# A change to a kernel

A Trainium2 kernel in raw Bass. Each change is traced through the code before it is run; then its result is given, and at the end why.

## The inputs

From the reference program:

~~~python
kernel_name = 'mk_seq_postln_d1_jaxref_r4_920df3'
_drawn_inputs = setup_inputs
def setup_inputs(seed: int=0):
    np.random.seed(seed)
    _w = jnp.asarray
    def _L0_attn_setup():
        import jax, jax.numpy as jnp
        import numpy as np
        B, T, C, H = (2, 512, 256, 16)
        HS = C // H
        def _rope_cos_sin(t, hs):
            pos = jnp.arange(t, dtype=jnp.float32)[:, None]
            i = jnp.arange(1, hs // 2 + 1, dtype=jnp.float32)[None]
            theta = 1.0 / 10000.0 ** (2.0 * (i - 1.0) / hs)
            ang = pos * theta
            return (jnp.cos(ang), jnp.sin(ang))
        def _apply_rope(u, cos, sin):
            u2 = u.reshape(*u.shape[:-1], HS // 2, 2)
            x0, x1 = (u2[..., 0], u2[..., 1])
            c = cos[None, None]
            s = sin[None, None]
            r0 = x0 * c - x1 * s
            r1 = x0 * s + x1 * c
            return jnp.stack([r0, r1], axis=-1).reshape(u.shape)
        key = jax.random.key(seed)
        ks = jax.random.split(key, 5)
        return {'x': jax.random.normal(ks[0], (B, T, C), dtype=jnp.float32), 'W_qkv': jax.random.normal(ks[1], (C, 3 * C), dtype=jnp.float32) * 0.02, 'b_qkv': jax.random.normal(ks[2], (3 * C,), dtype=jnp.float32) * 0.02, 'W_proj': jax.random.normal(ks[3], (C, C), dtype=jnp.float32) * 0.02, 'b_proj': jax.random.normal(ks[4], (C,), dtype=jnp.float32) * 0.02}
    _L0_attn_in = _L0_attn_setup()
    def _L0_ffn_setup():
        import jax, jax.numpy as jnp
        import numpy as np
        B, S, D = (4, 512, 256)
        E = 8
        DFF = 1024
        CAP_FACTOR = 1.25
        key = jax.random.key(seed)
        ks = jax.random.split(key, 4)
        std_gate = float(np.sqrt(0.1 / D))
        inputs = jax.random.normal(ks[0], (B, S, D), dtype=jnp.float32)
        gate_w = jax.random.normal(ks[1], (E, D), dtype=jnp.float32) * std_gate
        w1 = jax.random.normal(ks[2], (E, D, DFF), dtype=jnp.float32) * (1.0 / np.sqrt(D))
        b1 = jnp.zeros((E, DFF), dtype=jnp.float32)
        w2 = jax.random.normal(ks[3], (E, DFF, D), dtype=jnp.float32) * (1.0 / np.sqrt(DFF))
        b2 = jnp.zeros((E, D), dtype=jnp.float32)
        return {'inputs': inputs, 'gate_w': gate_w, 'w1': w1, 'b1': b1, 'w2': w2, 'b2': b2}
    _L0_ffn_in = _L0_ffn_setup()
    _d = {'L0_attn_x': _L0_attn_in['x'], 'L0_attn_W_qkv': _L0_attn_in['W_qkv'], 'L0_attn_b_qkv': _L0_attn_in['b_qkv'], 'L0_attn_W_proj': _L0_attn_in['W_proj'], 'L0_attn_b_proj': _L0_attn_in['b_proj'], 'L0_ffn_gate_w': _L0_ffn_in['gate_w'], 'L0_ffn_w1': _L0_ffn_in['w1'], 'L0_ffn_b1': _L0_ffn_in['b1'], 'L0_ffn_w2': _L0_ffn_in['w2'], 'L0_ffn_b2': _L0_ffn_in['b2']}
    _x0 = _d['L0_attn_x']
    _d['L0_attn_x'] = jax.random.normal(jax.random.fold_in(jax.random.key(seed), 1), (2, 2048, 256), dtype=_x0.dtype)
    del _x0
    return _d
def setup_inputs(seed=0):
    import zlib
    import numpy as np
    out = dict(_drawn_inputs(seed))
    spreads = {'L0_ffn_b1': (0.0, 0.569), 'L0_ffn_b2': (0.0, 0.406)}
    factors = {'L0_attn_W_qkv': 6.14, 'L0_attn_b_qkv': 4.281, 'L0_attn_W_proj': 3.342}
    for name, (base, spread) in spreads.items():
        noise = np.random.default_rng([zlib.crc32(name.encode()), seed]).standard_normal(out[name].shape)
        drawn = base * np.exp(spread * noise) if base else spread * noise
        out[name] = jnp.asarray(drawn.astype(out[name].dtype))
    for name, factor in factors.items():
        out[name] = (out[name] * factor).astype(out[name].dtype)
    return out
~~~

## The kernel

This version passes the check below. Parts that the changes do not touch are left out, as marked.

~~~python
import math
from contextlib import ExitStack
import numpy as np
import concourse.bass as bass
from concourse import mybir
F32 = mybir.dt.float32
BF16 = mybir.dt.bfloat16
F32R = mybir.dt.float32r
U32 = mybir.dt.uint32
ALU = mybir.AluOpType
ACT = mybir.ActivationFunctionType
AX = mybir.AxisListType
P = 128
B, T, C, H = 2, 2048, 256, 16
HS = C // H
KT = C // P
E, DFF = 8, 1024
CAP = math.ceil(1.25 * B * T / E)
CHUNK = 512
NCH = T // CHUNK
TPC = CHUNK // P
# ... lines 22 to 33 stand in the diff
LOWEST = -3.0e38
def in_register(engine, value):
    return value if isinstance(value, int) else engine.to_reg(value)
def project_qkv(nc, x, wqk, wv, bqk, bv2, rope_cos, rope_sin, ident, no_rows, pieces_d, v_d, slots_d):
    with ExitStack() as ctx:
        def sb(name, shape, dt=F32):
            return ctx.enter_context(nc.sbuf_tensor(name, shape, dt))
        def ps(name, shape, dt=F32):
            return ctx.enter_context(nc.psum_tensor(name, shape, dt))
        def sem(name):
            return ctx.enter_context(nc.semaphore(name))
        wqk_s = sb("wqk_s", [P, KT, 2 * C])
        wv_s = sb("wv_s", [P, KT, C])
        bqk_s = sb("bqk_s", [P, QKG])
        bv_s = sb("bv_s", [P, 2, C])
        cos_s = sb("cos_s", [P, T])
        sin_s = sb("sin_s", [P, T])
        id_s = sb("p1_id", [P, P])
        xin = [sb(f"xin{i}", [P, TPC, C]) for i in range(2)]
        xT = [sb(f"xT{i}", [P, KT, CHUNK]) for i in range(2)]
        raw = [sb(f"raw{i}", [P, QKG, CHUNK]) for i in range(2)]
# ... lines 55 to 63 stand in the diff
        psV = ps("psV", [P, TPC, C])
        id_loaded = sem("id_loaded")
        wqk_loaded = sem("wqk_loaded")
        wv_loaded = sem("wv_loaded")
        rope_loaded = [sem(f"rope_loaded_{part}") for part in ("first", "rest")]
# ... lines 69 to 74 left out
        rotated = sem("rotated")
        rot_scaled = sem("rot_scaled")
# ... lines 77 to 84 stand in the diff
        slots_filled = sem("slots_filled")
        pieces_stored = [sem(f"pieces_stored{i}") for i in range(2)]
        v_stored = [sem(f"v_stored{i}") for i in range(2)]
        primed = (*pieces_stored, raw_ready, v_ready, xT_ready, *v_stored, *x_turned)
        block = ctx.enter_context(nc.Block())
        @block.sync
# ... lines 91 to 96 stand in the diff
                sp.dma_start(xin[c % 2][:], x[b, c]).then_inc(x_loaded[c % 2], 16)
            def store(b, c):
                done = (NCH * b + c + 1)
# ... lines 100 to 108 stand in the diff
            sp.dma_start(bqk_s[:], bqk).then_inc(wqk_loaded, 16)
            for part, cols in enumerate((slice(0, CHUNK), slice(CHUNK, T))):
                sp.dma_start(cos_s[:, cols], rope_cos[:, cols]).then_inc(rope_loaded[part], 16)
                sp.dma_start(sin_s[:, cols], rope_sin[:, cols]).then_inc(rope_loaded[part], 16)
# ... lines 113 to 129 left out
            for i in range(2):
                sp.wait_ge(pieces_stored[i], 1 + 16 * NPIECE * B * NCH // 2)
                sp.wait_ge(v_stored[i], 1 + 16 * B * NCH // 2)
        @block.tensor
        def _(pe):
# ... lines 135 to 144 left out
            def project_qk(b, c):
                i, n = c % 2, NCH * b + c
                pe.wait_ge(xT_ready, 1 + KT * (n + 1))
                pe.wait_ge(raw_ready, 1 + QKG * n)
# ... lines 149 to 175 left out
            batch(B - 1, True)
        @block.scalar
        def _(act):
            def turn(b, c):
                i = c % 2
                act.wait_ge(x_turned[i], 1 + 2 * b + c // 2 + 1)
                for kt in range(KT):
# ... lines 183 to 188 stand in the diff
            def cut_hi(b, c, g):
                i, n = c % 2, NCH * b + c
                if g == 0:
# ... lines 192 to 201 stand in the diff
                    for g in range(QKG):
                        if g + 1 < QKG:
                            evacuate(b, c, g + 1)
                        elif c + 1 < NCH:
                            turn(b, c + 1)
# ... lines 207 to 215 stand in the diff
                batch(b, False)
            batch(B - 1, True)
        @block.vector
        def _(dve):
            for i in range(2):
                nc.vector.memset(vt[i][:], 1.0).then_inc(ones_set, 1)
            dve.wait_ge(ones_set, 2)
            dve.wait_ge(wv_loaded, 32)
            swap = [r ^ 1 for r in range(32)]
            def rope(b, c, g):
                i, n, cols = c % 2, NCH * b + c, slice(c * CHUNK, (c + 1) * CHUNK)
                done = QKG * n + g + 1
                raws = in_register(dve, 1 + done)
# ... lines 229 to 236 stand in the diff
                dve.wait_ge(cos_scaled, done)
# ... lines 238 to 249 stand in the diff
                        rope(b, c, g)
                    dve.wait_ge(v_stored[c % 2], 1 + 16 * (2 * b + c // 2))
                    for half in range(2):
                        dve.wait_ge(v_projected, 2 * (NCH * b + c) + half + 1)
                        tiles = slice(2 * half, 2 * half + 2)
                        nc.vector.tensor_tensor(vt[c % 2][:, tiles, :, 0:HS],
# ... lines 256 to 263 stand in the diff
                i, n, cols = c % 2, NCH * b + c, slice(c * CHUNK, (c + 1) * CHUNK)
                done = in_register(pool, 1 + QKG * n + g + 1)
                pool.wait_ge(rope_loaded[min(c, 1)], 32)
                pool.wait_ge(raw_ready, done)
                nc.gpsimd.tensor_tensor(xcos[i][:, g, :], raw[i][:, g, :], cos_s[:, cols],
# ... lines 269 to 276 stand in the diff
                    pool.wait_ge(pieces_stored[c % 2], 1 + 16 * NPIECE * (2 * b + c // 2))
                    for g in range(QKG):
# ... lines 279 to 281 left out
                    for g in range(QKG - 2, QKG):
                        cut_low(b, c, g)
ORDER = range(NCH - 1, -1, -1)
STEPS = [(c, kb, max(0, kb * P - c * CHUNK)) for c in ORDER for kb in range(TPC * (c + 1))]
NSTEP = len(STEPS)
LAST = [max(n for n, s in enumerate(STEPS) if s[0] == c) for c in range(NCH)]
DIAG = [n for n, (c, kb, _) in enumerate(STEPS) if kb >= TPC * c]
NQT = T // P
# ... lines 290 to 298 stand in the diff
    steps = range(FIRST_MAX, END_MAX)
    width = [CHUNK - STEPS[n][2] for n in steps]
    total, jobs = sum(width), [w for *_, w, _ in MAXJOBS]
    plan, m, seen, early = {}, EARLY, 0, sum(jobs[:EARLY])
    for n, w in zip(steps, width):
        seen += w
        start = m
        while m < NMAX and sum(jobs[:m + 1]) - early <= seen / total * (sum(jobs) - early) + 1e-6:
            m += 1
        plan[n] = range(start, m)
    assert m == NMAX
    return plan
PLAN = max_plan()
# ... lines 312 to 341 stand in the diff
        scores_ready = [sem(f"scores_ready{p}") for p in range(2)]
        exp_done = [sem(f"exp_done{p}") for p in range(2)]
        masked = sem("masked")
        pv_done = [sem(f"pv_done{i}") for i in range(2)]
        o_copied = sem("o_copied")
        o_stored = [sem(f"o_stored{i}") for i in range(2)]
# ... lines 348 to 356 stand in the diff
        def _(sp):
            for semaphore in primed:
                sp.sem_inc(semaphore, 1)
# ... lines 360 to 376 stand in the diff
                sp.wait_ge(o_copied, copied)
                sp.dma_start(o_d[NCH * b + c, g], o_s[c % 2][:]).then_inc(o_stored[c % 2], 16)
            def unit(u, b, g, i, ahead, two_ahead):
                for c in ORDER:
                    if c == 1 and ahead:
                        sp.wait_ge(ring_read, NRING * (u + 2))
                        load_max(1 - i)
                    store_o(u, b, g, c)
                    if two_ahead:
                        load_chunk(two_ahead[0], two_ahead[1], i, c)
# ... lines 387 to 397 stand in the diff
            with sp.Fori(0, half) as k:
# ... lines 399 to 401 left out
            with sp.Fori(0, half - 1) as k:
                for i in range(2):
                    unit(2 * k + NG + i, 1, 2 * k + i, i, True, (1, 2 * k + 2 + i))
            unit(UNITS - 2, B - 1, NG - 2, 0, True, None)
            unit(UNITS - 1, B - 1, NG - 1, 1, False, None)
            for i in range(2):
                sp.wait_ge(o_stored[i], 1 + 16 * UNITS * NCH // 2)
        @block.tensor
        def _(pe):
            def score_step(u, i, n, after=()):
                c, kb, off = STEPS[n]
# ... lines 413 to 422 stand in the diff
                        after[p]()
            def pv_step(u, i, n):
                c, kb, off = STEPS[n]
                for p in range(2):
                    pe.wait_ge(exp_done[p], NSTEP * u + n + 1)
                if n in DIAG:
                    pe.wait_ge(masked, len(DIAG) * u + DIAG.index(n) + 1)
                if kb == 0:
                    pe.wait_ge(o_copied, 1 + NCH * u + NCH - 1 - c)
                for j in range(HPU):
                    last = nc.tensor.matmul(out_p[j * VW:(j + 1) * VW, off:CHUNK],
                                            v_s[i][:, kb, j * VW:(j + 1) * VW], probs[n % 2][:, j, off:CHUNK],
                                            start=(kb == 0), stop=(n == LAST[c]))
                last.then_inc(pv_done[n % 2], 1)
            def max_job(u, i, m):
# ... lines 438 to 458 stand in the diff
                    max_job(u, i, m)
            def unit(u, i, uses, ahead):
                for n in range(1, NSTEP):
                    if ahead and n == TURN_AT:
                        turn_maxima(u + 1)
                    if ahead == 2 and n in EARLY_PLAN:
                        unit_, i_, uses_, jobs = u + 2, i, uses[0] + 1, EARLY_PLAN[n]
                    else:
                        unit_, i_, uses_, jobs = u + 1, 1 - i, uses[1], PLAN[n] if ahead and n in PLAN else range(0)
                    score_step(u, i, n, (lambda: maxima(unit_, i_, uses_, jobs[0:1]),
                                         lambda: maxima(unit_, i_, uses_, jobs[1:3])))
                    if n == 1:
                        pe.wait_ge(v_loaded[i], 16 * uses[0])
                    pv_step(u, i, n - 1)
                    maxima(unit_, i_, uses_, jobs[3:])
# ... lines 474 to 488 stand in the diff
                unit(2 * k + 1, 1, (k + 1, k + 2), 2)
# ... lines 490 to 492 left out
        def _(act):
            def exp_step(u, n):
                off = STEPS[n][2]
                for p in range(2):
                    act.wait_ge(scores_ready[p], NSTEP * u + n + 1)
                    if p == 0:
                        act.wait_ge(pv_done[n % 2], 1 + (NSTEP // 2) * u + n // 2)
                    nc.scalar.activation(probs[n % 2][:, 2 * p:2 * p + 2, off:CHUNK], scores[p][:, :, off:CHUNK],
                                         ACT.Exp, scale=SCALE).then_inc(exp_done[p], 1)
            def copy_o(u, c):
                n = LAST[c]
                act.wait_ge(pv_done[n % 2], 1 + (NSTEP // 2) * u + n // 2 + 1)
                act.wait_ge(o_stored[c % 2], 1 + 16 * (2 * u + (NCH - 1 - c) // 2))
                nc.scalar.activation(o_s[c % 2][:], out_p[:], ACT.Copy).then_inc(o_copied, 1)
# ... lines 507 to 518 left out
            unit(UNITS - 1, False)
# ... lines 520 to 526 stand in the diff
                qt, t, j, w, diag = MAXJOBS[m]
                out = part_max[:, qt, j, t:t + 1]
                if diag:
                    full = in_register(dve, NRING * u + m + 1)
                    read = in_register(dve, NRING * u + m - 3)
                    dve.wait_ge(const_loaded, 32)
                    dve.wait_ge(ring_full, full)
                    if not (isinstance(u, int) and u == 0 and m < 4):
                        dve.wait_ge(ring_read, read)
                    nc.vector.tensor_tensor_reduce(out=scratch[:, j, 0:w], in0=ring[m % 3][:, 0:w],
                                                   in1=mask_s[:, CHUNK - w:CHUNK], scale=1.0, scalar=LOWEST,
                                                   op0=ALU.add, op1=ALU.max, accum_out=out).then_inc(ring_read, 1)
                else:
                    dve.wait_ge(ring_full, NRING * u + m + 1)
# ... lines 541 to 563 stand in the diff
            with dve.Fori(1, UNITS) as u:
                for m in range(NMAX):
                    read_max(u, m)
# ... lines 567 to 574 stand in the diff
                    done = in_register(pool, NSTEP * u + n + 1)
                    pool.wait_ge(const_loaded, 32)
                    for p in range(2):
                        pool.wait_ge(exp_done[p], done)
                    block_ = probs[n % 2][:, :, off:off + P]
                    nc.gpsimd.affine_select(out=block_, in_=block_, compare_op=ALU.is_ge, fill=0.0, base=0,
                                            pattern=[[0, HPU], [1, P]], channel_multiplier=-1).then_inc(masked, 1)
RW = C + 4
# ... lines 583 to 585 left out
NBLK = CAP // P
FT = DFF // P
assert CAP == NBLK * P
def project_and_gate(nc, x, o_d, wproj, bproj, gate, ident, before, ones, prefer, slot_base, tok0, slots_d, out_d,
                     w_whole, w_first):
    with ExitStack() as ctx:
        def sb(name, shape, dt=F32):
            return ctx.enter_context(nc.sbuf_tensor(name, shape, dt))
        def ps(name, shape, dt=F32):
            return ctx.enter_context(nc.psum_tensor(name, shape, dt))
        def sem(name):
            return ctx.enter_context(nc.semaphore(name))
# ... lines 598 to 600 left out
        id_s = sb("p3_id", [P, P])
        before_s = sb("before_s", [P, P], BF16)
        ones_s = sb("ones_s", [P, P], BF16)
# ... lines 604 to 624 left out
        rows = [sb(f"rows{i}", [P, TPC, RW]) for i in range(2)]
# ... lines 626 to 688 left out
        def _(sp):
            for semaphore in primed:
                sp.sem_inc(semaphore, 1)
            def load(n, i):
                sp.dma_start(o_s[i][:], o_d[n]).then_inc(loaded[i], 16)
                sp.dma_start(x_s[i][:], x[n]).then_inc(loaded[i], 16)
            def load_two_ahead(n, i):
                turned, summed = in_register(sp, TPC * (n + 1)), in_register(sp, n + 1)
                sp.wait_ge(w_loaded, 16 * (n_w - 1))
                sp.wait_ge(o_turned, turned)
                sp.wait_ge(xb_ready, summed)
                load(n + 2, i)
            def store(n, i):
                done = in_register(sp, 1 + TPC * (n + 1))
                sp.wait_ge(w_loaded, 16 * (n_w - 1))
                sp.wait_ge(plain_ready, done)
# ... lines 705 to 814 left out
        def _(act):
            act.wait_ge(w_loaded, 16 * (n_w - 1))
            act.wait_ge(set_up, 2)
            def copy_yT(n, t):
                act.wait_ge(y_turned, TPC * n + t + 1)
                nc.scalar.activation(yT[t % 2][:], psB[:], ACT.Copy).then_inc(yT_ready, 1)
# ... lines 821 to 825 left out
            def copy_x1T(n):
                act.wait_ge(x1_turned, n + 1)
                for kt in range(KT):
                    nc.scalar.activation(x1T[:, kt, :], psD[:, kt, :], ACT.Copy).then_inc(x1T_ready, 1)
# ... lines 830 to 860 left out
        def _(dve):
            nc.vector.memset(eps_s[:], EPS).then_inc(set_up, 1)
            nc.vector.memset(count_s[:], 0.0).then_inc(set_up, 1)
            for i in range(2):
                nc.vector.memset(rows[i][:, :, C:RW], 0.0).then_inc(set_up, 1)
            dve.wait_ge(set_up, 4)
            dve.wait_ge(w_loaded, 16 * (n_w - 1))
            def normalise(n, t):
# ... lines 869 to 871 left out
                nc.vector.reciprocal(rden[t % 2][:], heads[:, :, HS]).then_inc(den_ready, 1)
                dve.wait_ge(den_ready, m + 1)
                nc.vector.tensor_tensor(y_s[t % 2][:], heads[:, :, 0:HS],
                                        rden[t % 2][:].unsqueeze(2).to_broadcast([P, H, HS]),
                                        ALU.mult).then_inc(y_ready, 1)
            def residual(n, i, t):
# ... lines 878 to 885 left out
                done = in_register(dve, m + 1)
                dve.wait_ge(set_up, 4)
                dve.wait_ge(stat_ready, done)
# ... lines 889 to 979 left out
        def _(pool):
# ... lines 981 to 989 left out
            def send(n, i):
                done = in_register(pool, 1 + (n + 1))
# ... lines 992 to 1009 left out
def experts(nc, slots_d, w_whole, w1, b1, w2, b2, ident, out_d):
    with ExitStack() as ctx:
        def sb(name, shape, dt=F32):
            return ctx.enter_context(nc.sbuf_tensor(name, shape, dt))
        def ps(name, shape, dt=F32):
            return ctx.enter_context(nc.psum_tensor(name, shape, dt))
        def sem(name):
            return ctx.enter_context(nc.semaphore(name))
        id_s = sb("p4_id", [P, P])
# ... lines 1019 to 1050 left out
        const_loaded = sem("p4_const")
# ... lines 1052 to 1056 left out
        turned = sem("turned")
# ... lines 1058 to 1075 left out
        def _(sp):
# ... lines 1077 to 1082 left out
            sp.dma_start(id_s[:], ident).then_inc(const_loaded, 16)
# ... lines 1084 to 1087 left out
            with sp.Fori(0, E // 2 - 1) as k:
                for i in range(2):
# ... lines 1090 to 1092 left out
                    sp.wait_ge(const_loaded, 16)
                    sp.wait_ge(z_ready, used)
                    load_rows(e + 2, i)
                    sp.wait_ge(const_loaded, 16)
# ... lines 1097 to 1099 left out
        def _(pe):
            def turn(e, i, uses, groups):
                if groups[0] == 0:
                    pe.wait_ge(xe_loaded[i], 48 * uses)
                for s in groups:
# ... lines 1105 to 1110 left out
                    last.then_inc(turned, 1)
            def up(e, i):
                pe.wait_ge(w_lo_ready, NCUT * e + NCUT // 2)
                pe.wait_ge(x_lo_ready, NT * (e + 1))
                for ft in range(FT):
                    cols = slice(ft * P, (ft + 1) * P)
                    if not (isinstance(e, int) and e == 0 and ft < 2):
                        pe.wait_ge(relu_done, 2 * FT * e + 2 * (ft - 1))
                    for part, (b0, b1_) in enumerate(PARTS):
                        out = psH[2 * (ft % 2) + part][:, 0:(b1_ - b0) * P]
                        for kt in range(KT):
                            hi, lo = (x[i][:].rearrange("p (b k) q -> p b k q", k=KT)[:, b0:b1_, kt, :]
# ... lines 1123 to 1145 left out
            pe.wait_ge(const_loaded, 16)
# ... lines 1147 to 1157 left out
        def _(act):
            def take_turn(e, i, groups):
                for s in groups:
                    group = TURNS[s]
                    act.wait_ge(turned, NT * e + s + 1)
                    nc.scalar.activation(x_hi[i][:, 4 * s:4 * s + len(group), :].rearrange("p a q -> p (a q)"),
                                         psX[s % 2][:, 0:len(group) * P], ACT.Copy).then_inc(x_hi_ready, 1)
# ... lines 1165 to 1173 left out
            def cut_weights(e, i, piece):
# ... lines 1175 to 1177 left out
                nc.scalar.activation(w_hi[i][m][:, part, :], w_whole[m][:, part, :],
                                     ACT.Copy).then_inc(w_hi_ready, 1)
# ... lines 1180 to 1202 left out
        def _(dve):
            nc.vector.memset(eps_s[:], EPS).then_inc(eps_set, 1)
            def cut_rows(e, i, groups):
                for s in groups:
                    group = TURNS[s]
                    dve.wait_ge(x_hi_ready, NT * e + s + 1)
                    hi, lo = (x[i][:, 4 * s:4 * s + len(group), :].rearrange("p a q -> p (a q)") for x in (x_hi, x_lo))
                    nc.vector.tensor_tensor(lo, psX[s % 2][:, 0:len(group) * P], hi, ALU.subtract).then_inc(x_lo_ready, 1)
            def cut_hidden(e):
                for ft in range(FT):
# ... lines 1213 to 1215 left out
                    nc.vector.tensor_tensor(h_lo[:, ft, :], h_whole[ft % 2][:], h_hi[:, ft, :],
                                            ALU.subtract).then_inc(h_lo_ready, 1)
            def combine(e, i, blk):
# ... lines 1219 to 1222 left out
                nc.vector.scalar_tensor_tensor(z[h][:], eo[h][:], xe[i][:, blk, PROB:PROB + 1],
                                               xe[i][:, blk, 0:C], ALU.mult, ALU.add).then_inc(z_ready, 1)
                dve.wait_ge(z_ready, n + 1)
                nc.vector.bn_stats(stats[h][:], z[h][:]).then_inc(stat_ready, 1)
                done = in_register(dve, n + 1)
                dve.wait_ge(eps_set, 1)
                dve.wait_ge(stat_ready, done)
                nc.vector.bn_aggr(mv[h][:], stats[h][:]).then_inc(mv_ready, 1)
            def norm(e, i, blk):
# ... lines 1232 to 1235 left out
                nc.vector.tensor_scalar(fin[i][:, blk, :], z[h][:], mv[h][:, 0:1], rstd[h][:, 0:1],
                                        ALU.subtract, ALU.mult).then_inc(fin_ready, 1)
            def finish(e, i, uses, last=False):
                dve.wait_ge(xe_loaded[i], 48 * uses)
                dve.wait_ge(sent[i], 16 + 16 * NBLK * (uses - 1))
# ... lines 1241 to 1248 left out
            for piece, (m, part) in enumerate(CUTS):
                dve.wait_ge(w_hi_ready, piece + 1)
                nc.vector.tensor_tensor(w_lo[0][m][:, part, :], w_whole[m][:, part, :], w_hi[0][m][:, part, :],
                                        ALU.subtract).then_inc(w_lo_ready, 1)
# ... lines 1253 to 1263 left out
        def _(pool):
            for i in range(2):
                nc.gpsimd.dma_start(primer[i:i + 1, :], ident[i:i + 1, :]).then_inc(sent[i], 16)
            def cut_weights(e, i, piece):
                pool.wait_ge(w_hi_ready, NCUT * e + piece + 1)
                m, part = CUTS[piece]
                nc.gpsimd.tensor_tensor(w_lo[i][m][:, part, :], w_whole[m][:, part, :], w_hi[i][m][:, part, :],
                                        ALU.subtract).then_inc(w_lo_ready, 1)
            def expert(e, i, last):
                for blk in range(NBLK):
                    if blk < NCUT and not last:
                        cut_weights(e + 1, 1 - i, blk)
                    done = in_register(pool, NBLK * e + blk + 1)
# ... lines 1277 to 1279 left out
                    pool.wait_ge(fin_ready, done)
# ... lines 1281 to 1291 left out
def constants():
    bf = mybir.dt.np(BF16)
    row = np.arange(P)
# ... lines 1295 to 1298 left out
    causal = np.zeros((P, CHUNK), np.float32)
    causal[:, CHUNK - P:] = np.where(row[:, None] >= row[None], 0.0, LOWEST)
    no_row = np.zeros((P, RW), np.float32)
    no_row[:, TOKEN] = NOWHERE
    eye = np.eye(P, dtype=np.float32)
    return {
        "rope_cos": np.cos(angle).astype(np.float32),
        "rope_sin": (np.sin(angle) * sign).astype(np.float32),
# ... lines 1307 to 1313 stand in the diff
        "slot_base": np.broadcast_to((CAP * np.arange(E)).astype(np.float32), (P, TPC, E)).copy(),
        "tok0": (row[:, None] + P * np.arange(TPC)[None]).astype(np.float32),
    }
def program(nc, a, out, scratch):
    x = a["x"].rearrange("b (c t p) d -> b c p t d", t=TPC, p=P)
    pieces, v, o, slots = scratch
    project_qkv(nc, x, a["wqk"].rearrange("(k p) n -> p k n", p=P), a["wv"].rearrange("(k p) n -> p k n", p=P),
                a["bqk"], a["bv2"], a["rope_cos"], a["rope_sin"], a["ident"],
                a["no_row"].unsqueeze(1).to_broadcast([P, E * NBLK, RW]),
# ... lines 1323 to 1330 stand in the diff
        w_whole = (w1_whole, w2_whole)
        project_and_gate(nc, x.rearrange("b c p t d -> (b c) p t d"), o.rearrange("n g p q -> n p g q"),
                         a["wproj"].rearrange("(k p) n -> p k n", p=P), a["bproj"],
                         a["gate"].rearrange("(k p) e -> p k e", p=P), a["ident"], a["before"], a["ones16"],
                         a["prefer"], a["slot_base"], a["tok0"], slots,
                         out.rearrange("b (c t p) d -> (b c) p t d", t=TPC, p=P), w_whole, (w1[0], w2[0]))
        experts(nc, slots.rearrange("(e n p) w -> e p n w", e=E, p=P), w_whole, w1, a["b1"], w2, a["b2"],
                a["ident"], out.rearrange("b t d -> (b t) d"))
def kernel(L0_attn_x, L0_attn_W_qkv, L0_attn_b_qkv, L0_attn_W_proj, L0_attn_b_proj, L0_ffn_gate_w,
# ... lines 1340 to 1359 left out
    arrays = {k: np.ascontiguousarray(a) for k, a in arrays.items()}
    nc = bacc.Bacc("TRN2", target_bir_lowering=False, num_devices=1)
# ... lines 1362 to 1368 stand in the diff
~~~

## The check

Each version is built for the chip and then run in the instruction-level simulator with its race detector on. The run must end, and the outputs must be finite and agree with the reference within bounds. A version can fail by a data race, a semaphore race, a deadlock, NaN or inf, wrong values, a read of memory that it has not written, or a refusal by the build. The simulator fills memory that was never written with NaN and refuses most reads of bytes that still belong to an earlier tile.

## Change 1, to the kernel above

~~~diff
--- before.py
+++ after.py
@@ -22,12 +22,15 @@
 QKG = 2 * C // P
 SCALE = 1.0 / math.sqrt(HS)
 EPS = 1e-5
-TERMS = [(0, 0), (0, 1), (1, 0), (1, 1), (0, 2), (2, 0)]
+TERMS = [(0, 0), (0, 1), (1, 0)]
 NTERM = len(TERMS)
 SROWS = NTERM * HS
-NPIECE = 3
+NPIECE = 2
 KROWS = SROWS + NPIECE
 HPU = 4
+HALF = P // 2
+NPAIR = HPU // 2
+assert KROWS <= HALF
 NG = H // HPU
 UNITS = B * NG
 VW = 2 * HS
@@ -55,9 +58,8 @@
         rot = [sb(f"rot{i}", [P, QKG, CHUNK]) for i in range(2)]
         rots = [sb(f"rots{i}", [P, QKG, CHUNK]) for i in range(2)]
         xcos = [sb(f"xcos{i}", [P, QKG, CHUNK]) for i in range(2)]
-        hi = [sb(f"hi{i}", [P, QKG, CHUNK], BF16) for i in range(2)]
-        mid = [sb(f"mid{i}", [P, QKG, CHUNK], BF16) for i in range(2)]
-        low = [sb(f"low{i}", [P, QKG, CHUNK], BF16) for i in range(2)]
+        hi = [sb(f"hi{i}", [P, QKG, CHUNK], F32R) for i in range(2)]
+        low = [sb(f"low{i}", [P, QKG, CHUNK], F32R) for i in range(2)]
         vt = [sb(f"vt{i}", [P, TPC, H, VW]) for i in range(2)]
         psT = ps("psT", [P, KT, CHUNK])
         psP = ps("psP", [P, QKG, CHUNK])
@@ -77,8 +79,6 @@
         cos_scaled = sem("cos_scaled")
         roped = sem("roped")
         hi_ready = sem("hi_ready")
-        rest_ready = sem("rest_ready")
-        mid_ready = sem("mid_ready")
         low_ready = sem("low_ready")
         ones_set = sem("ones_set")
         v_ready = sem("v_ready")
@@ -91,6 +91,7 @@
         def _(sp):
             for semaphore in primed:
                 sp.sem_inc(semaphore, 1)
+            sp.sem_inc(low_ready, 2 * QKG)
             def load_x(b, c):
                 k = 2 * b + c // 2
                 sp.wait_ge(x_turned[c % 2], 1 + k)
@@ -100,9 +101,9 @@
                 cols = slice(c * CHUNK, (c + 1) * CHUNK)
                 sp.wait_ge(v_ready, 1 + 2 * done)
                 sp.dma_start(v_d[b, c], vt[c % 2][:].rearrange("p t h w -> p t (h w)")).then_inc(v_stored[c % 2], 16)
-                for n, (ready, piece) in enumerate(((hi_ready, hi), (mid_ready, mid), (low_ready, low))):
-                    sp.wait_ge(ready, QKG * done)
-                    sp.dma_start(pieces_d[b, n, :, :, cols], piece[c % 2][:]).then_inc(pieces_stored[c % 2], 16)
+                for n, (ready, piece, start) in enumerate(((hi_ready, hi, 0), (low_ready, low, 2 * QKG))):
+                    sp.wait_ge(ready, start + QKG * done)
+                    sp.dma_start(pieces_d[b, n, :, :, cols], piece[c % 2][:].bitcast(F32)).then_inc(pieces_stored[c % 2], 16)
             sp.dma_start(id_s[:], ident).then_inc(id_loaded, 16)
             sp.dma_start(xin[0][:], x[0, 0]).then_inc(x_loaded[0], 16)
             sp.dma_start(wqk_s[:], wqk).then_inc(wqk_loaded, 16)
@@ -183,6 +184,8 @@
                     nc.scalar.activation(xT[i][:, kt, :], psT[:, kt, :], ACT.Copy).then_inc(xT_ready, 1)
             def evacuate(b, c, g):
                 i, n = c % 2, NCH * b + c
+                if g == 0:
+                    act.wait_ge(low_ready, QKG * (n + 1))
                 act.wait_ge(qk_projected, QKG * n + g + 1)
                 nc.scalar.activation(raw[i][:, g, :], psP[:, g, :], ACT.Identity,
                                      bias=bqk_s[:, g:g + 1]).then_inc(raw_ready, 1)
@@ -192,10 +195,6 @@
                     act.wait_ge(pieces_stored[i], 1 + 16 * NPIECE * (2 * b + c // 2))
                 act.wait_ge(roped, QKG * n + g + 1)
                 nc.scalar.activation(hi[i][:, g, :], raw[i][:, g, :], ACT.Copy).then_inc(hi_ready, 1)
-            def cut_mid(b, c, g):
-                i, n = c % 2, NCH * b + c
-                act.wait_ge(rest_ready, QKG * n + g + 1)
-                nc.scalar.activation(mid[i][:, g, :], rots[i][:, g, :], ACT.Copy).then_inc(mid_ready, 1)
             def batch(b, last_one):
                 for c in range(NCH):
                     evacuate(b, c, 0)
@@ -207,9 +206,6 @@
                         elif not last_one:
                             turn(b + 1, 0)
                         cut_hi(b, c, g)
-                        if g:
-                            cut_mid(b, c, g - 1)
-                    cut_mid(b, c, QKG - 1)
             turn(0, 0)
             act.wait_ge(wqk_loaded, 32)
             with act.Fori(0, B - 1) as b:
@@ -229,8 +225,6 @@
                 dve.wait_ge(rope_loaded[min(c, 1)], 32)
                 dve.wait_ge(raw_ready, raws)
                 nc.vector.stream_shuffle(rot[i][:, g, :], raw[i][:, g, :], mask=swap).then_inc(rotated, 1)
-                if g:
-                    rest(b, c, g - 1)
                 dve.wait_ge(rotated, done)
                 nc.vector.tensor_tensor(rots[i][:, g, :], rot[i][:, g, :], sin_s[:, cols],
                                         ALU.mult).then_inc(rot_scaled, 1)
@@ -238,12 +232,6 @@
                 dve.wait_ge(rot_scaled, done)
                 nc.vector.tensor_tensor(raw[i][:, g, :], xcos[i][:, g, :], rots[i][:, g, :],
                                         ALU.add).then_inc(roped, 1)
-            def rest(b, c, g):
-                i, done = c % 2, QKG * (NCH * b + c) + g + 1
-                dve.wait_ge(hi_ready, done)
-                dve.wait_ge(roped, done)
-                nc.vector.tensor_tensor(rots[i][:, g, :], raw[i][:, g, :], hi[i][:, g, :],
-                                        ALU.subtract).then_inc(rest_ready, 1)
             with dve.Fori(0, B) as b:
                 for c in range(NCH):
                     for g in range(QKG):
@@ -256,8 +244,6 @@
                                                 psV[:, tiles, :].rearrange("p t (h d) -> p t h d", d=HS),
                                                 bv_s[:].rearrange("p t (h d) -> p t h d", d=HS),
                                                 ALU.add).then_inc(v_ready, 1)
-                        if half == 0:
-                            rest(b, c, QKG - 1)
         @block.gpsimd
         def _(pool):
             def scale_cos(b, c, g):
@@ -269,8 +255,8 @@
                                         ALU.mult).then_inc(cos_scaled, 1)
             def cut_low(b, c, g):
                 i, n = c % 2, NCH * b + c
-                pool.wait_ge(mid_ready, QKG * n + g + 1)
-                nc.gpsimd.tensor_tensor(low[i][:, g, :], rots[i][:, g, :], mid[i][:, g, :],
+                pool.wait_ge(hi_ready, QKG * n + g + 1)
+                nc.gpsimd.tensor_tensor(low[i][:, g, :], raw[i][:, g, :], hi[i][:, g, :],
                                         ALU.subtract).then_inc(low_ready, 1)
             with pool.Fori(0, B) as b:
                 for c in range(NCH):
@@ -290,9 +276,8 @@
 MAXJOBS = [(i, t, j, min(CHUNK, (i + 1) * P - t * CHUNK), t == i // TPC)
            for t in ORDER for i in range(TPC * t, NQT) for j in range(HPU)]
 NMAX = len(MAXJOBS)
-TURNED = (slice(0, 2), slice(2, 4))
-NRING = NMAX + 2
-assert NRING % 3 == 0 and NSTEP % 2 == 0
+NRING = NMAX + 1
+assert NSTEP % 2 == 0
 EARLY, FIRST_MAX, END_MAX, TURN_AT = 20, 1, 33, 35
 EARLY_EACH = 4
 def max_plan():
@@ -312,30 +297,30 @@
 EARLY_PLAN = {n: range(min(EARLY, EARLY_EACH * k), min(EARLY, EARLY_EACH * (k + 1)))
               for k, n in enumerate(range(TURN_AT, NSTEP))}
 EARLY_REST = range(min(EARLY, EARLY_EACH * (NSTEP - TURN_AT)), EARLY)
-def attention(nc, pieces_d, v_d, causal, ident16, o_d):
+def attention(nc, pieces_d, v_d, causal, ident, o_d):
     with ExitStack() as ctx:
         def sb(name, shape, dt=F32):
             return ctx.enter_context(nc.sbuf_tensor(name, shape, dt))
         def sem(name):
             return ctx.enter_context(nc.semaphore(name))
-        q_stack = [sb(f"q_stack{i}", [P, HPU, T], BF16) for i in range(2)]
-        k_stack = [sb(f"k_stack{i}", [P, HPU, T], BF16) for i in range(2)]
+        q_stack = [sb(f"q_stack{i}", [P, NPAIR, T], F32R) for i in range(2)]
+        k_stack = [sb(f"k_stack{i}", [P, NPAIR, T], F32R) for i in range(2)]
         v_s = [sb(f"v_s{i}", [P, NQT, HPU * VW]) for i in range(2)]
         probs = [sb(f"probs{i}", [P, HPU, CHUNK]) for i in range(2)]
         o_s = [sb(f"o_s{i}", [P, CHUNK]) for i in range(2)]
         mask_s = sb("mask_s", [P, CHUNK])
-        id16 = sb("id16", [P, P], BF16)
+        id_s = sb("p2_id", [P, P])
+        ones_s = sb("p2_ones", [P // 4, P])
         scratch = sb("scratch", [P, HPU, CHUNK])
         part_max = sb("part_max", [P, NQT, HPU, NCH])
-        row_max = sb("row_max", [P, HPU, NQT])
-        max_rest = sb("max_rest", [P, HPU, NQT])
-        max_pieces = sb("max_pieces", [P, NPIECE + 1, HPU, NQT], BF16)
-        max_rows = sb("max_rows", [P, 2, P], BF16)
+        row_max = sb("row_max", [P, P])
+        max_rows = [sb(f"max_rows_{piece}", [HPU * NQT, P], F32R) for piece in ("hi", "lo")]
         scores = [ctx.enter_context(nc.psum_tensor(f"scores{p}", [P, 2, CHUNK], F32)) for p in range(2)]
         ring = [ctx.enter_context(nc.psum_tensor(f"ring{i}", [P, CHUNK], F32)) for i in range(3)]
         out_p = ctx.enter_context(nc.psum_tensor("out_p", [P, CHUNK], F32))
         const_loaded = sem("const_loaded")
-        ones_set = sem("ones_row_set")
+        ones_set = sem("ones_set")
+        ones_loaded = sem("ones_loaded")
         maxima_set = sem("maxima_set")
         stack_loaded = [[sem(f"stack{i}_loaded{c}") for c in range(NCH)] for i in range(2)]
         v_loaded = [sem(f"v_loaded{i}") for i in range(2)]
@@ -348,9 +333,8 @@
         ring_full = sem("ring_full")
         ring_read = sem("ring_read")
         fold = sem("fold")
-        pieces_ready = sem("pieces_ready")
+        max_hi_ready = sem("max_hi_ready")
         max_loaded = [sem(f"max_loaded{i}") for i in range(2)]
-        N_FOLD = 4
         primed = (o_copied, *o_stored, *pv_done)
         block = ctx.enter_context(nc.Block())
         @block.sync
@@ -360,17 +344,25 @@
             def load_chunk(b, g, i, c):
                 cols = slice(c * CHUNK, (c + 1) * CHUNK)
                 for r, (qp, kp) in enumerate(TERMS):
-                    rows = slice(r * HS, (r + 1) * HS)
-                    for stack, side, piece in ((q_stack, 0, qp), (k_stack, 1, kp)):
-                        sp.dma_start(stack[i][rows, :, cols],
-                                     pieces_d[b, piece, side, g, :, :, cols]).then_inc(stack_loaded[i][c], 16)
+                    for par in range(2):
+                        rows = slice(par * HALF + r * HS, par * HALF + (r + 1) * HS)
+                        for stack, side, piece in ((q_stack, 0, qp), (k_stack, 1, kp)):
+                            sp.dma_start(stack[i][rows, :, cols].bitcast(F32),
+                                         pieces_d[b, piece, side, g, par, :, :, cols]).then_inc(stack_loaded[i][c], 16)
             def load_v(b, g, i):
                 sp.dma_start(v_s[i][:], v_d[b, :, :, :, g]).then_inc(v_loaded[i], 16)
             def load_max(i):
                 for pc in range(NPIECE):
-                    at = (pc % 2) * HPU * NQT
-                    sp.dma_start(q_stack[i][SROWS + pc:SROWS + pc + 1],
-                                 max_rows[at:at + HPU * NQT, pc // 2, :]).then_inc(max_loaded[i], 16)
+                    for par in range(2):
+                        row = par * HALF + SROWS + pc
+                        sp.dma_start(q_stack[i][row:row + 1].bitcast(F32),
+                                     max_rows[pc][par * NPAIR * NQT:(par + 1) * NPAIR * NQT, :].bitcast(F32)
+                                     ).then_inc(max_loaded[i], 16)
+            def load_ones(i):
+                for pc in range(NPIECE):
+                    for par in range(2):
+                        row = par * HALF + SROWS + pc
+                        sp.dma_start(k_stack[i][row:row + 1].bitcast(F32), ones_s[:]).then_inc(ones_loaded, 16)
             def store_o(u, b, g, c):
                 copied = in_register(sp, 1 + NCH * u + NCH - c)
                 sp.wait_ge(const_loaded, 32)
@@ -387,11 +379,14 @@
                 if two_ahead:
                     load_v(two_ahead[0], two_ahead[1], i)
             sp.dma_start(mask_s[:], causal).then_inc(const_loaded, 16)
-            sp.dma_start(id16[:], ident16).then_inc(const_loaded, 16)
+            sp.dma_start(id_s[:], ident).then_inc(const_loaded, 16)
             for i in range(2):
                 for c in ORDER:
                     load_chunk(0, i, i, c)
                 load_v(0, i, i)
+            sp.wait_ge(ones_set, 1)
+            for i in range(2):
+                load_ones(i)
             sp.wait_ge(ring_read, NRING)
             load_max(0)
             half = NG // 2
@@ -413,10 +408,10 @@
                 for p in range(2):
                     pe.wait_ge(exp_done[p], NSTEP * u + n)
                     for hh in range(2):
-                        j = 2 * p + hh
+                        rows = slice(hh * HALF, hh * HALF + KROWS)
                         last = nc.tensor.matmul(scores[p][:, hh, off:CHUNK],
-                                                k_stack[i][0:KROWS, j, kb * P:(kb + 1) * P],
-                                                q_stack[i][0:KROWS, j, c * CHUNK + off:(c + 1) * CHUNK],
+                                                k_stack[i][rows, p, kb * P:(kb + 1) * P],
+                                                q_stack[i][rows, p, c * CHUNK + off:(c + 1) * CHUNK],
                                                 start=True, stop=True)
                     last.then_inc(scores_ready[p], 1)
                     if after:
@@ -438,21 +433,18 @@
                 qt, t, j, w, _ = MAXJOBS[m]
                 if not (isinstance(u, int) and u == 0 and m < 3):
                     pe.wait_ge(ring_read, NRING * u + m - 2)
-                nc.tensor.matmul(ring[m % 3][:, 0:w], q_stack[i][0:SROWS, j, qt * P:(qt + 1) * P],
-                                 k_stack[i][0:SROWS, j, t * CHUNK:t * CHUNK + w],
+                rows = slice(j % 2 * HALF, j % 2 * HALF + SROWS)
+                nc.tensor.matmul(ring[m % 3][:, 0:w], q_stack[i][rows, j // 2, qt * P:(qt + 1) * P],
+                                 k_stack[i][rows, j // 2, t * CHUNK:t * CHUNK + w],
                                  start=True, stop=True).then_inc(ring_full, 1)
             def wait_chunk(i, m, uses):
                 qt, t, j, _, _ = MAXJOBS[m]
                 if (qt, j) == (TPC * t, 0):
-                    pe.wait_ge(stack_loaded[i][t], 16 * 2 * NTERM * uses)
+                    pe.wait_ge(stack_loaded[i][t], 16 * 4 * NTERM * uses)
             def turn_maxima(u):
-                pe.wait_ge(pieces_ready, u + 1)
-                for s, pieces in enumerate(TURNED):
-                    m = NMAX + s
-                    pe.wait_ge(ring_read, NRING * u + m - 2)
-                    nc.tensor.transpose(ring[m % 3][:, 0:P // 2].bitcast(BF16),
-                                        max_pieces[:, pieces].rearrange("p c j i -> p (c j i)"),
-                                        id16[:]).then_inc(ring_full, 1)
+                pe.wait_ge(fold, u + 1)
+                pe.wait_ge(ring_read, NRING * u + NMAX - 2)
+                nc.tensor.transpose(ring[NMAX % 3][:, 0:P], row_max[:], id_s[:]).then_inc(ring_full, 1)
             def maxima(u, i, uses, jobs):
                 for m in jobs:
                     wait_chunk(i, m, uses)
@@ -474,15 +466,15 @@
                 if ahead == 2:
                     maxima(u + 2, i, uses[0] + 1, EARLY_REST)
                 if ahead:
-                    pe.wait_ge(max_loaded[1 - i], 16 * NPIECE * uses[1])
+                    pe.wait_ge(max_loaded[1 - i], 16 * 2 * NPIECE * uses[1])
                     score_step(u + 1, 1 - i, 0)
                 pv_step(u, i, NSTEP - 1)
             pe.wait_ge(const_loaded, 32)
             maxima(0, 0, 1, range(NMAX))
             turn_maxima(0)
             maxima(1, 1, 1, range(EARLY))
-            pe.wait_ge(ones_set, 2)
-            pe.wait_ge(max_loaded[0], 16 * NPIECE)
+            pe.wait_ge(ones_loaded, 16 * 2 * 2 * NPIECE)
+            pe.wait_ge(max_loaded[0], 16 * 2 * NPIECE)
             score_step(0, 0, 0)
             with pe.Fori(0, UNITS // 2 - 1) as k:
                 unit(2 * k, 0, (k + 1, k + 1), 2)
@@ -520,7 +512,8 @@
         @block.vector
         def _(dve):
             nc.vector.memset(part_max[:], LOWEST).then_inc(maxima_set, 1)
-            nc.vector.memset(max_pieces[:], 0.0).then_inc(maxima_set, 1)
+            nc.vector.memset(row_max[:], 0.0).then_inc(maxima_set, 1)
+            nc.vector.memset(ones_s[:], 1.0).then_inc(ones_set, 1)
             dve.wait_ge(maxima_set, 2)
             dve.wait_ge(const_loaded, 32)
             def read_max(u, m):
@@ -541,23 +534,15 @@
                     nc.vector.tensor_reduce(out, ring[m % 3][:, 0:w], axis=AX.X, op=ALU.max).then_inc(ring_read, 1)
             def fold_maxima(u):
                 dve.wait_ge(ring_read, NRING * u + NMAX)
-                nc.vector.tensor_reduce(row_max[:].rearrange("p j i -> p i j"), part_max[:], axis=AX.X,
+                nc.vector.tensor_reduce(row_max[:, 0:HPU * NQT].rearrange("p (r s i) -> p i s r", r=2, s=NPAIR),
+                                        part_max[:].rearrange("p i (s r) c -> p i s r c", r=2), axis=AX.X,
                                         op=ALU.max).then_inc(fold, 1)
-                dve.wait_ge(fold, N_FOLD * u + 1)
-                nc.vector.tensor_scalar(max_pieces[:, 0], row_max[:], -1.0, None, ALU.mult).then_inc(fold, 1)
-                dve.wait_ge(fold, N_FOLD * u + 2)
-                nc.vector.scalar_tensor_tensor(max_rest[:], row_max[:], -1.0, max_pieces[:, 0],
-                                               ALU.mult, ALU.subtract).then_inc(fold, 1)
-                dve.wait_ge(fold, N_FOLD * u + 3)
-                nc.vector.tensor_copy(max_pieces[:, 1], max_rest[:]).then_inc(fold, 1)
-                dve.wait_ge(fold, N_FOLD * u + 4)
-                nc.vector.tensor_tensor(max_pieces[:, 2], max_rest[:], max_pieces[:, 1],
-                                        ALU.subtract).then_inc(pieces_ready, 1)
-                for s in range(2):
-                    m = NMAX + s
-                    dve.wait_ge(ring_full, NRING * u + m + 1)
-                    nc.vector.tensor_copy(max_rows[:, s, :],
-                                          ring[m % 3][:, 0:P // 2].bitcast(BF16)).then_inc(ring_read, 1)
+                dve.wait_ge(ring_full, NRING * u + NMAX + 1)
+                turned = ring[NMAX % 3][0:HPU * NQT, 0:P]
+                nc.vector.tensor_scalar(max_rows[0][:], turned, -1.0, None, ALU.mult).then_inc(max_hi_ready, 1)
+                dve.wait_ge(max_hi_ready, u + 1)
+                nc.vector.scalar_tensor_tensor(max_rows[1][:], turned, -1.0, max_rows[0][:],
+                                               ALU.mult, ALU.subtract).then_inc(ring_read, 1)
             for m in range(NMAX):
                 read_max(0, m)
             fold_maxima(0)
@@ -567,8 +552,6 @@
                 fold_maxima(u)
         @block.gpsimd
         def _(pool):
-            for i in range(2):
-                nc.gpsimd.memset(k_stack[i][SROWS:KROWS], 1.0).then_inc(ones_set, 1)
             with pool.Fori(0, UNITS) as u:
                 for d, n in enumerate(DIAG):
                     off = STEPS[n][2]
@@ -1307,7 +1290,6 @@
         "causal": causal,
         "no_row": no_row,
         "ident": eye,
-        "ident16": eye.astype(bf),
         "before": (row[:, None] < row[None]).astype(bf),
         "ones16": np.ones((P, P), bf),
         "prefer": np.broadcast_to((E - np.arange(E)).astype(np.float32), (P, TPC, E)).copy(),
@@ -1323,8 +1305,8 @@
                 pieces.rearrange("b n (g p) t -> b n p g t", p=P),
                 v.rearrange("b (c t p) w -> b c p t w", t=TPC, p=P),
                 slots.rearrange("(n p) w -> p n w", p=P))
-    attention(nc, pieces.rearrange("b n (s g j d) t -> b n s g d j t", s=2, g=NG, j=HPU),
-              v.rearrange("b (t p) (g w) -> b p t w g", p=P, g=NG), a["causal"], a["ident16"], o)
+    attention(nc, pieces.rearrange("b n (s g h r d) t -> b n s g r d h t", s=2, g=NG, h=NPAIR, r=2),
+              v.rearrange("b (t p) (g w) -> b p t w g", p=P, g=NG), a["causal"], a["ident"], o)
     w1, w2 = a["w1"].rearrange("e (k p) n -> e p k n", p=P), a["w2"].rearrange("e (f p) n -> e p f n", p=P)
     with (nc.sbuf_tensor("w1_whole", [P, KT, DFF], F32) as w1_whole,
           nc.sbuf_tensor("w2_whole", [P, FT, C], F32) as w2_whole):
@@ -1362,7 +1344,7 @@
     a = {k: nc.dram_tensor(k, v.shape, mybir.dt.from_np(v.dtype), kind="ExternalInput").ap() for k, v in arrays.items()}
     out = nc.dram_tensor("out", [B, T, C], F32, kind="ExternalOutput").ap()
     scratch = [nc.dram_tensor(n, s, dt, kind="Internal").ap() for n, s, dt in (
-        ("pieces_d", [B, NPIECE, 2 * C, T], BF16), ("v_d", [B, T, H * VW], F32),
+        ("pieces_d", [B, NPIECE, 2 * C, T], F32), ("v_d", [B, T, H * VW], F32),
         ("o_d", [B * NCH, NG, P, CHUNK], F32), ("slots_d", [E * CAP, RW], F32))]
     program(nc, a, out, scratch)
     return run_bass_kernel_spmd(nc, [arrays], core_ids=[0]).results[0]["out"]
~~~

### Trace

1. Hunks in diff order.
   - Constants: `TERMS` 6→3, `NPIECE` 3→2, so SROWS = 48 and KROWS = 50. `HALF` = 64 and `NPAIR` = 2 are new.
   - `hi`/`low` become F32R; `mid`, `rest_ready` and `mid_ready` go. `low_ready` is primed by 2*QKG = 8.
   - `store` sends two pieces, bitcast to F32.
   - `evacuate` gains a `low_ready` wait; `cut_mid` and `rest` go; `cut_low` reads `raw` and `hi`.
   - `TURNED` goes, NRING becomes NMAX + 1, and `NRING % 3 == 0` leaves the assert.
   - Attention tensors: stacks [P, 2, T] F32R, `id_s`, `ones_s`, `row_max` [P, P], two `max_rows`. New semaphores are `ones_loaded` and `max_hi_ready`.
   - `load_chunk`/`load_max` run per parity; `load_ones` is new; score and maxima matmuls use partition halves.
   - `turn_maxima` does one fp32 transpose; `fold_maxima` is rewritten. Host views and `pieces_d` dtype follow.

2. First phase, `low_ready`. Is the priming consistent? `act.wait_ge(low_ready, QKG * (n + 1))` is 4 at n=0 and 8 at n=1, both met by the 8 from SP. At n=2 it is 12, meaning the four lows of chunk 0. At n=7 it is 32, the lows of chunks 0 to 5. So `raw[i]` is rewritten only after chunk n-2's `cut_low` has read it. SP waits `8 + 4*done`, which matches. Pool cannot increment before ACT has passed its first wait of 4, so no other increment can stand in for the priming.

3. Removed blocks took the waits on `hi_ready`, `roped` (DVE) and `rest_ready` (ACT) with them. Does any buffer lose its guard?
   - `rots[i]` is now read only by the DVE add. Its rewrite two chunks later follows `raw_ready`, which ACT raises after `cut_hi` waited `roped`.
   - `xcos[i]` follows the same chain through `pool.wait_ge(raw_ready, done)`.
   - `hi[i]` is rewritten after `pieces_stored[i]` reached 1 + 32*(2b + c//2), two DMAs per chunk, and after `low_ready` n-2.
   - The final SP count is 16*2*2*4//2 = 128, equal to 4 chunks times 32.
   All of these are guarded.

4. Could ACT waiting on Pool lock up? Chunk n's first evacuation needs Pool's lows of n-2, which need hi of n-2, issued earlier on ACT. No cycle appears. Lines 279 to 281, with part of the Pool loop, are left out.

5. Space: `hi`/`low` take 32 KiB in place of 24 KiB for the bf16 trio. The attention stacks stay at 16 KiB each (2*2048*4 against 4*2048*2). Growth is small.

6. Layout. With view `(s g h r d)`, head j = 2h + r. The score uses `rows = hh*HALF`, pair p, giving j = 2p + hh. The maxima use `j % 2` and `j // 2`. The fold writes `row_max` as `(r s i)` from `(s r)`, and row par*32 + s*16 + i after the transpose lands at stack row par*64 + 48 + pc, pair s, column i*128 + token. These agree.

7. Uninitialised rows? A score reads 0:50 or 64:114. Rows 0:48 and 64:112 come from `load_chunk`, 4*3 = 12 DMAs, matching `16 * 4 * NTERM * uses`. Rows 48 and 49, and the two at 112, come from `load_max` (4 DMAs, `16 * 2 * NPIECE`) and `load_ones` (8 DMAs, 128 = `16 * 2 * 2 * NPIECE`). `row_max` columns 64 to 127 are memset to zero before the transpose. No gap is left.

8. Row tiles: K=50 at partition 0 and at 64 are different row tiles. The Trainium skill's PSUM page says two TensorE writes from different row tiles must not meet in one bank. `scores[p][:, hh, :]` is 2 KiB per hh, so each hh has its own bank; consecutive ring jobs use separate tensors, and within a unit a job that reuses a ring tensor first waits on `ring_read` for the read of the job three back. Clear.

9. Operand legality: the transpose is fp32 in and out, and `tensor_scalar`/`scalar_tensor_tensor` take one PSUM tensor input each, `turned`. The fold's reduce has four free dims, with input strides 16, 8, 4, 1. Nothing printed forbids it. Whether the build demands a rounding producer for F32R stacks loaded by bitcast DMA, the Trainium skill does not say.

10. Ring arithmetic. Jobs per unit are 4*(4+8+12+16) = 160, so NMAX = 160 and NRING = 161. Slots are chosen by local m (`ring[m % 3]`), while the wait `NRING * u + m - 2` counts globally, and 161 % 3 = 2. Does the three-back wait still name the slot's previous user across a unit boundary? The tail runs 157→1, 158→2, 159→0, 160 (transpose)→1, then next unit 0→0, 1→1, 2→2.

11. Job 0 of unit 1 waits for 161 - 2 = 159 reads, so 159's read of slot 0 is not named. Before it, however, PE ran `pe.wait_ge(fold, u + 1)`, and the fold follows `ring_read >= NRING * u + NMAX` = 160. That closes job 0. The transpose itself into slot 1 waits 158 and the same fold, so it is also closed.

12. Job 1 of unit 1 writes `ring[1]` after `ring_read >= 161 + 1 - 2 = 160`. The value 160 was already reached before the fold. The transpose's result lies in `ring[160 % 3] = ring[1]`, and its reading is announced only by the 161st `ring_read`, on the `scalar_tensor_tensor`. So nothing makes job 1 wait for either DVE read of `turned`.

13. Could something else order them? In the prologue PE runs `turn_maxima(0)` and then `maxima(1, 1, 1, range(EARLY))` directly. Job 0 waits on `stack_loaded[1][3]`, which is DMA only. Job 1's `wait_chunk` condition fails for j = 1. DVE waits `ring_full >= 161`, then runs `tensor_scalar`, waits on its own `max_hi_ready`, and runs the second read. PE has no wait on `max_hi_ready`. `max_loaded[0]`, which would follow SP's `ring_read` wait, comes after the early jobs. Job 1 is therefore unordered against both reads of the same 128 columns in the same bank.

14. Middle trip: in the loop, `turn_maxima(u + 1)` runs at n = 35 and `EARLY_PLAN[35]` = jobs 0 to 3 follow at once. Job 0 goes after score half 0, job 1 after half 1. The score steps wait on `exp_done` from ACT, not on DVE, so the hole repeats. Job 2 waits 161 and is safe, but comes too late for job 1. DVE's `read_max` for job 1 follows its fold in queue order, which does not hold back PE.

15. Weighing: the unordered write to `ring[1]` against the DVE reads is present on every schedule from the first unit. Wrong or corrupted maxima would be its consequence, and the detector should meet the conflict first. A build refusal over F32R producers is possible but unsupported. The forecast is a data race on the PSUM ring bank.

Verdict before the run: it fails with a data race (chance of passing: 5 in 100).

### Result

The version failed with a data race.

~~~text
PsumBankConflict: PSUM bank conflict (core 0): DVE READ(ring1) and the earlier PE WRITE(ring1) both use PSUM bank 5, partitions 0-31, and nothing orders them: the earlier instruction is PE instruction #355 and engine DVE is only synchronized with PE instructions through #353.
Prior Instruction I-2106 :  PE Matmult wait:S[ring_read]>=160 out=[dt.float32@ring1_set:[[512, 128], [1, 128]]] in=[dt.float32r@k_stack1_set+263680:[[4096, 48], [1, 128]], dt.float32r@q_stack1_set+263680:[[4096, 48], [1, 128]]] start_tensor_calc=True stop_tensor_calc=True tile_size=(64, 128) tile_position=(64, 0)  update:S[ring_full]++1
Current Instruction I-7054 : DVE TensorScalarPtr wait:S[ring_full]>=161 out=[dt.float32r@max_rows_hi_set:[[128, 64], [1, 128]]] in=[dt.float32@ring1_set:[[512, 64], [1, 128]], -1] op0=AluOpType.mult reverse0=False op1=AluOpType.bypass reverse1=False apply_transpose=False is_tensor_scalar_addr=False is_scalar_tensor_tensor=False is_tensor_tensor_scan=False negate_second_output=False  update:S[max_hi_ready]++1
~~~

## Trying a fix

Steps 12 and 13 found it: I-2106, waiting for `ring_read` at 160, is job 1 in odd-head tile position (64, 0). I-7054 is the first read of `turned` in `ring1`. Job 2 alone waits for 161, so the transpose belongs in its slot, 2.

~~~diff
--- before.py
+++ after.py
@@ -445,5 +445,5 @@
                 pe.wait_ge(fold, u + 1)
                 pe.wait_ge(ring_read, NRING * u + NMAX - 2)
-                nc.tensor.transpose(ring[NMAX % 3][:, 0:P], row_max[:], id_s[:]).then_inc(ring_full, 1)
+                nc.tensor.transpose(ring[2][:, 0:P], row_max[:], id_s[:]).then_inc(ring_full, 1)
             def maxima(u, i, uses, jobs):
                 for m in jobs:
@@ -539,5 +539,5 @@
                                         op=ALU.max).then_inc(fold, 1)
                 dve.wait_ge(ring_full, NRING * u + NMAX + 1)
-                turned = ring[NMAX % 3][0:HPU * NQT, 0:P]
+                turned = ring[2][0:HPU * NQT, 0:P]
                 nc.vector.tensor_scalar(max_rows[0][:], turned, -1.0, None, ALU.mult).then_inc(max_hi_ready, 1)
                 dve.wait_ge(max_hi_ready, u + 1)
~~~

Slot 2 was last used by job 158, whose read precedes `fold`. Next-unit jobs 0 and 1 take slots 0 and 1, already read before the fold; job 2 waits for read 161, the second read of `turned`. Counts and space stay unchanged, and no wait cycle arises, since DVE needs only the transpose. The loop uses the same two lines. What remains is a later fault or a precision loss that the early stop hid. Chance of passing: 84 in 100.

The patched version passed the check.

The run confirms that pinning the transpose to `ring[2]` cures the conflict on the simulator's schedule; the patched version was not run on a chip. Job 2 already waited for both reads of `turned`, so the patch adds no wait and gives up no overlap. NRING stays 161: the order at the unit boundary now rests on that fixed slot and on PE's wait for `fold`. No further place in the printed lines shows the slip.

## Why change 1 failed

The deciding rule comes from the code: the slot's next writer must wait for that slot's last read. Before the change, NRING was 162, the asserted multiple of 3, so job 1 waited for 162 + 1 - 2 = 161, the first `tensor_copy` out of `ring[1]`.

A run on a chip could go wrong: job 1 can overwrite the maxima before they are read. Overlapping accesses by two engines to one bank and quadrant raise `PSUM_COLLISION` and can give wrong reads, as the Trainium skill's PSUM page states.

The trace in hindsight. The forecast was right; steps 10 to 13 decided it.

Step 14 has one false number for its middle trip: "Job 2 waits 161". There the jobs belong to unit u + 2, so job 2 waits 161 * (u + 2), at least 322; 161 holds only for unit 1. Its conclusion stands.

Step 4 rested partly on left-out lines. Step 9 left open whether the build accepts F32R stacks loaded by bitcast DMA; the patched version, which keeps them, settles that for the build and simulator.

To carry over. When a change alters how many entries a unit puts through a shared ring, check that the per-unit count is still a multiple of the slot number if slots use a local index and waits use a global count. If it is not, run the first jobs after the unit boundary by hand and see that each slot's last read is ordered before its next write.
